# GNN residual-norm kernel: tail of the dense pass reordered around the score combination, early Sqrt activation, edge endpoints held in one tensor, unused names removed

A Trainium2 kernel in raw Bass, reviewed for correctness before it was run.

## The reference

~~~python
import numpy as np
import jax
import jax.numpy as jnp
def _softmax(x, axis=-1):
    return jax.nn.softmax(x, axis=axis)
def _gelu(x):
    return jax.nn.gelu(x, approximate=True)
def _silu(x):
    return jax.nn.silu(x)
def _sigmoid(x):
    return jax.nn.sigmoid(x)
def _layernorm(x, axis=-1, eps=1e-05):
    m = jnp.mean(x, axis=axis, keepdims=True)
    v = jnp.var(x, axis=axis, keepdims=True)
    return (x - m) / jnp.sqrt(v + eps)
def _scatter_add(tgt, idx, src, axis=0):
    return tgt.at[idx].add(src)
def _segment_sum(src, seg, n):
    return jax.ops.segment_sum(src, seg, n)
kernel_name = 'mk_gnn_resnorm_d1_gnn_r64_e32840'
def setup_inputs(seed: int=0):
    np.random.seed(seed)
    _w = jnp.asarray
    def _rec_inputs():
        import jax
        import jax.numpy as jnp
        _gk = jax.random.key(seed)
        x = -0.000202 + 1 * jax.random.normal(jax.random.fold_in(_gk, 1), (100000, 128), jnp.float32)
        src = jax.random.randint(jax.random.fold_in(_gk, 2), (25000,), 0, 100000, jnp.int32)
        dst = jax.random.randint(jax.random.fold_in(_gk, 3), (25000,), 0, 100000, jnp.int32)
        _o = jnp.argsort(dst, stable=True)
        src = src[_o]
        dst = dst[_o]
        edge_attr_64 = -9.77346e-05 + 0.999888 * jax.random.normal(jax.random.fold_in(_gk, 11), (25000, 64), jnp.float32)
        edge_weight1 = jax.random.uniform(jax.random.fold_in(_gk, 13), (25000, 1), jnp.float32, 0.0, 0.999998)
        node_vec1 = jax.random.uniform(jax.random.fold_in(_gk, 14), (100000, 1), jnp.float32, 0.0, 0.999884)
        return (x, src, dst, edge_attr_64, edge_weight1, node_vec1)
    x, src, dst, edge_attr_64, edge_weight1, node_vec1 = _rec_inputs()
    def _L0_gnn_setup():
        import jax, jax.numpy as jnp
        import numpy as np
        N_NODES, N_EDGES = (50000, 12500)
        NODE_DIM, EDGE_DIM, HIDDEN, HEADS = (128, 64, 128, 8)
        HEAD_DIM = HIDDEN // HEADS
        key = jax.random.key(seed)
        ks = jax.random.split(key, 24)
        def lin(k, fan_in, fan_out):
            lim = 1.0 / np.sqrt(fan_in)
            kw, kb = jax.random.split(k)
            W = jax.random.uniform(kw, (fan_in, fan_out), jnp.float32, -lim, lim)
            b = jax.random.uniform(kb, (fan_out,), jnp.float32, -lim, lim)
            return (W, b)
        inp = {}
        inp['nodes'] = jax.random.normal(ks[0], (N_NODES, NODE_DIM), jnp.float32)
        inp['edges'] = jax.random.normal(ks[1], (N_EDGES, EDGE_DIM), jnp.float32)
        inp['edge_index'] = jax.random.randint(ks[2], (2, N_EDGES), 0, N_NODES, jnp.int32)
        inp['conservation_scores'] = jax.random.uniform(ks[3], (N_NODES, 1), jnp.float32)
        inp['distances'] = jax.random.uniform(ks[4], (N_EDGES, 1), jnp.float32)
        inp['Wq'], inp['bq'] = lin(ks[5], NODE_DIM, HIDDEN)
        inp['Wk'], inp['bk'] = lin(ks[6], NODE_DIM, HIDDEN)
        inp['Wv'], inp['bv'] = lin(ks[7], NODE_DIM, HIDDEN)
        inp['We'], inp['be'] = lin(ks[8], EDGE_DIM, HEADS)
        inp['Wc1'], inp['bc1'] = lin(ks[9], 1, 32)
        inp['Wc2'], inp['bc2'] = lin(ks[10], 32, HEADS)
        inp['Wd1'], inp['bd1'] = lin(ks[11], 1, 16)
        inp['Wd2'], inp['bd2'] = lin(ks[12], 16, HEADS)
        inp['Wo'], inp['bo'] = lin(ks[13], HIDDEN, NODE_DIM)
        inp['gamma'] = jnp.ones((NODE_DIM,), jnp.float32)
        inp['beta'] = jnp.zeros((NODE_DIM,), jnp.float32)
        return inp
    _L0_gnn_all = _L0_gnn_setup()
    _L0_gnn_in = {k: v for k, v in _L0_gnn_all.items() if k in ('Wq', 'bq', 'Wk', 'bk', 'Wv', 'bv', 'We', 'be', 'Wc1', 'bc1', 'Wc2', 'bc2', 'Wd1', 'bd1', 'Wd2', 'bd2', 'Wo', 'bo', 'gamma', 'beta')}
    del _L0_gnn_all
    return {'x': x, 'src': src, 'dst': dst, 'edge_attr_64': edge_attr_64, 'edge_weight1': edge_weight1, 'node_vec1': node_vec1, 'L0_gnn_Wq': _L0_gnn_in['Wq'], 'L0_gnn_bq': _L0_gnn_in['bq'], 'L0_gnn_Wk': _L0_gnn_in['Wk'], 'L0_gnn_bk': _L0_gnn_in['bk'], 'L0_gnn_Wv': _L0_gnn_in['Wv'], 'L0_gnn_bv': _L0_gnn_in['bv'], 'L0_gnn_We': _L0_gnn_in['We'], 'L0_gnn_be': _L0_gnn_in['be'], 'L0_gnn_Wc1': _L0_gnn_in['Wc1'], 'L0_gnn_bc1': _L0_gnn_in['bc1'], 'L0_gnn_Wc2': _L0_gnn_in['Wc2'], 'L0_gnn_bc2': _L0_gnn_in['bc2'], 'L0_gnn_Wd1': _L0_gnn_in['Wd1'], 'L0_gnn_bd1': _L0_gnn_in['bd1'], 'L0_gnn_Wd2': _L0_gnn_in['Wd2'], 'L0_gnn_bd2': _L0_gnn_in['bd2'], 'L0_gnn_Wo': _L0_gnn_in['Wo'], 'L0_gnn_bo': _L0_gnn_in['bo'], 'L0_gnn_gamma': _L0_gnn_in['gamma'], 'L0_gnn_beta': _L0_gnn_in['beta']}
def reference(x, src, dst, edge_attr_64, edge_weight1, node_vec1, L0_gnn_Wq, L0_gnn_bq, L0_gnn_Wk, L0_gnn_bk, L0_gnn_Wv, L0_gnn_bv, L0_gnn_We, L0_gnn_be, L0_gnn_Wc1, L0_gnn_bc1, L0_gnn_Wc2, L0_gnn_bc2, L0_gnn_Wd1, L0_gnn_bd1, L0_gnn_Wd2, L0_gnn_bd2, L0_gnn_Wo, L0_gnn_bo, L0_gnn_gamma, L0_gnn_beta):
    import jax
    import jax.numpy as jnp
    def _L0_gnn_ref(nodes, edges, edge_index, conservation_scores, distances, Wq, bq, Wk, bk, Wv, bv, We, be, Wc1, bc1, Wc2, bc2, Wd1, bd1, Wd2, bd2, Wo, bo, gamma, beta):
        import jax, jax.numpy as jnp
        import numpy as np
        N_NODES, N_EDGES = (50000, 12500)
        NODE_DIM, EDGE_DIM, HIDDEN, HEADS = (128, 64, 128, 8)
        HEAD_DIM = HIDDEN // HEADS
        N = nodes.shape[0]
        src, tgt = (edge_index[0], edge_index[1])
        q = (nodes @ Wq + bq).reshape(N, HEADS, HEAD_DIM)
        k = (nodes @ Wk + bk).reshape(N, HEADS, HEAD_DIM)
        v = (nodes @ Wv + bv).reshape(N, HEADS, HEAD_DIM)
        scores = jnp.einsum('ehd,ehd->eh', q[src], k[tgt]) / np.sqrt(HEAD_DIM)
        scores = scores + edges @ We + be
        cons = jax.nn.sigmoid(jax.nn.relu(conservation_scores @ Wc1 + bc1) @ Wc2 + bc2)
        scores = scores * cons[tgt]
        scores = scores + jax.nn.relu(distances @ Wd1 + bd1) @ Wd2 + bd2
        seg_max = jax.ops.segment_max(scores, tgt, num_segments=N)
        w = jnp.exp(scores - seg_max[tgt])
        seg_sum = jax.ops.segment_sum(w, tgt, num_segments=N)
        weights = w / seg_sum[tgt]
        attended = weights[..., None] * v[tgt]
        agg = jax.ops.segment_sum(attended, tgt, num_segments=N).reshape(N, HIDDEN)
        out = agg @ Wo + bo
        x = nodes + out
        mu = jnp.mean(x, axis=-1, keepdims=True)
        var = jnp.var(x, axis=-1, keepdims=True)
        return (x - mu) / jnp.sqrt(var + 1e-05) * gamma + beta
    edge_index = jnp.stack([src, dst])
    x = _layernorm(x + _L0_gnn_ref(x, edge_attr_64, edge_index, node_vec1, edge_weight1, L0_gnn_Wq, L0_gnn_bq, L0_gnn_Wk, L0_gnn_bk, L0_gnn_Wv, L0_gnn_bv, L0_gnn_We, L0_gnn_be, L0_gnn_Wc1, L0_gnn_bc1, L0_gnn_Wc2, L0_gnn_bc2, L0_gnn_Wd1, L0_gnn_bd1, L0_gnn_Wd2, L0_gnn_bd2, L0_gnn_Wo, L0_gnn_bo, L0_gnn_gamma, L0_gnn_beta), axis=-1)
    return x
_drawn_inputs = setup_inputs
def setup_inputs(seed=0):
    import zlib
    import numpy as np
    out = dict(_drawn_inputs(seed))
    spreads = {'L0_gnn_gamma': (1.0, 0.2), 'L0_gnn_beta': (0.0, 0.1)}
    factors = {'edge_attr_64': 64.0,
     'edge_weight1': 64.0,
     'node_vec1': 64.0,
     'L0_gnn_Wq': 64.0,
     'L0_gnn_bq': 64.0,
     'L0_gnn_Wk': 64.0,
     'L0_gnn_bk': 64.0,
     'L0_gnn_bv': 8.0,
     'L0_gnn_We': 64.0,
     'L0_gnn_be': 64.0,
     'L0_gnn_Wc1': 64.0,
     'L0_gnn_bc1': 64.0,
     'L0_gnn_Wc2': 64.0,
     'L0_gnn_bc2': 64.0,
     'L0_gnn_Wd1': 64.0,
     'L0_gnn_bd1': 64.0,
     'L0_gnn_Wd2': 64.0,
     'L0_gnn_bd2': 64.0}
    for name, (base, spread) in spreads.items():
        noise = np.random.default_rng([zlib.crc32(name.encode()), seed]).standard_normal(out[name].shape)
        drawn = base * np.exp(spread * noise) if base else spread * noise
        out[name] = jnp.asarray(drawn.astype(out[name].dtype))
    for name, factor in factors.items():
        out[name] = (out[name] * factor).astype(out[name].dtype)
    return out
~~~

## The kernel before

This version passed the check below.

Parts that the change does not touch are left out, as marked.

~~~python
from contextlib import ExitStack
import concourse.bass as bass
from concourse import mybir
F32 = mybir.dt.float32
BF16 = mybir.dt.bfloat16
I32 = mybir.dt.int32
ALU = mybir.AluOpType
ACT = mybir.ActivationFunctionType
AX = mybir.AxisListType
P = 128
N_NODES = 100000
D = 128
E_DIM = 64
HEADS = 8
HEAD_DIM = D // HEADS
CONS_H = 32
DIST_H = 16
N_EDGES = 25000
TILES = -(-N_EDGES // P)
PAD_EDGES = P * TILES
G = 4
GROUPS = TILES // G
GE = G * P
XN = D + 1
ROWS = 8
DVE_ROWS = (2, 2)
POOL_ROWS = 7
CW = ROWS * D
CHUNK = P * ROWS
FULL_CHUNKS = N_NODES // CHUNK
REST_P = (N_NODES - FULL_CHUNKS * CHUNK) // ROWS
CHUNKS = FULL_CHUNKS + 1
UNROLL = 4
XG_EARLY = 4
SLOTS2 = 8
PEELED = 2
JOINT2 = CHUNKS + 2 - 3
S_PARTS = [0, 2, 14, 22, 29, 35, 40, 45, GROUPS]
EPS = 1e-5
BIG = 3e38
NO_ROW = 131072.0
CONSTS, CONST_COLS = {}, 0
for _name, _rows, _cols in (
        ("Wq", D, D), ("Wk", D, D), ("Wv", D, D), ("Wo", D, D), ("bq", D, 1), ("bk", D, 1),
        ("We2", 2 * E_DIM, 2 * HEADS), ("Wc1s", G, G * CONS_H), ("Wd1s", G, G * DIST_H),
        ("Wc2s", G * CONS_H, G * HEADS), ("Wd2s", G * DIST_H, G * HEADS), ("bc1s", G * CONS_H, 1),
        ("bd1s", G * DIST_H, 1), ("be", P, HEADS), ("bc2", P, HEADS), ("bd2", P, HEADS), ("gamma", P, D),
        ("bo", P, D)):
    CONSTS[_name] = (_rows, _cols, CONST_COLS)
    CONST_COLS += _cols
assert TILES % G == 0 and REST_P * ROWS + FULL_CHUNKS * CHUNK == N_NODES
assert CHUNKS == 2 * GROUPS and GROUPS == 12 * UNROLL + 1 and E_DIM * 2 == P
def after(engine, sem, count):
    if not isinstance(count, int) or count > 0:
        engine.wait_ge(sem, count)
class Memory:
    pass
def gnn_kernel(nc, a, out):
    ctx = ExitStack()
    with ctx:
        m = Memory()
        def sb(name, shape, dt=F32):
            return ctx.enter_context(nc.sbuf_tensor(name, shape, dt))
        def sem(name):
            return ctx.enter_context(nc.semaphore(name))
        ident = sb("ident", [P, P])
        eps = sb("eps", [P, 1])
        ones = sb("ones", [P, P])
        ones_bf = sb("ones_bf", [P, P], BF16)
        consts = sb("consts", [P, CONST_COLS])
        def const(name):
            rows, cols, at = CONSTS[name]
            return consts[0:rows, at:at + cols]
        Wq, Wk, Wv, Wo = (const(n) for n in ("Wq", "Wk", "Wv", "Wo"))
        bq, bk = const("bq"), const("bk")
        head_sel3 = sb("head_sel3", [P, 3 * HEADS])
        head_sel = head_sel3[:, HEADS:2 * HEADS]
        We2 = const("We2")
        Wc1s, Wd1s = const("Wc1s"), const("Wd1s")
        Wc2s, Wd2s = const("Wc2s"), const("Wd2s")
        bc1, bd1 = const("bc1s"), const("bd1s")
        be_b, bc2_b, bd2_b = const("be"), const("bc2"), const("bd2")
        gamma_b, bo_b = const("gamma"), const("bo")
        bias_rows = sb("bias_rows", [P, 3, D], BF16)
        beta_rows, bo_rows, bv_rows = (bias_rows[:, n:n + 1, :].to_broadcast([P, G, D]) for n in range(3))
        src_i = sb("src_i", [P, TILES], I32)
        dst_i = sb("dst_i", [P, TILES], I32)
        dist = sb("dist", [P, TILES])
        dst_f = sb("dst_f", [P, TILES])
        unsorted_p = sb("unsorted_p", [P, 1])
        unsorted_i = sb("unsorted_i", [P, 1], I32)
        same = sb("same", [P, TILES])
        cont = sb("cont", [P, HEADS * TILES + 1])
        in_first = sb("in_first", [P, TILES])
        in_last = sb("in_last", [P, TILES])
        neg_first = sb("neg_first", [P, TILES])
        neg_last = sb("neg_last", [P, TILES])
        link8 = sb("link8", [P, 2, HEADS])
        link_r = sb("link_r", [HEADS, 2, P])
# ... lines 100 to 103 left out
        carry = sb("carry", [P, 2, HEADS])
        rep_f = sb("rep_f", [P, TILES])
        scat_f = sb("scat_f", [P, TILES])
        scat_i = sb("scat_i", [P, TILES], I32)
        x_in = sb("x_in", [P, UNROLL, CW])
        y = sb("y", [P, UNROLL, CW])
        o = sb("o", [P, 2, CW])
        st = sb("st", [P, 2, 2, ROWS, 6])
        tmp = sb("tmp", [P, 2, 5, 2, ROWS])
        norm = sb("norm", [P, 2, 2, 2, ROWS])
        xs = sb("xs", [P, 2, G, D])
        xd = sb("xd", [P, 2, G, XN])
        st1, st2 = st[:, :, 0], st[:, :, 1]
        tmp1, tmp2 = tmp[:, :, :, 0], tmp[:, :, :, 1]
        norm1, norm2 = norm[:, :, :, 0], norm[:, :, :, 1]
        idx = sb("idx", [P, 2, 2, G], I32)
        dist_s = sb("dist_s", [P, 2, G])
        ea = sb("ea", [P, 2, G * E_DIM])
        xsT = sb("xsT", [P, GE])
        xdT = sb("xdT", [P, TILES * P])
        eaT = sb("eaT", [P, 2 * P])
        cdT = sb("cdT", [G, 2 * P])
        qT = sb("qT", [P, GE])
        prod = sb("prod", [P, GE])
        h1 = sb("h1", [G * CONS_H, P])
        h2 = sb("h2", [G * DIST_H, P])
        cons_all = sb("cons_all", [P, HEADS, TILES])
        dist_all = sb("dist_all", [P, HEADS, TILES])
        scores = sb("scores", [P, HEADS, TILES])
        scat_stage = sb("scat_stage", [P, UNROLL, G], I32)
        x_flat = x_in[:, :, :].rearrange("p a b -> p (a b)")
        y_flat = y[:, :, :].rearrange("p a b -> p (a b)")
        o_flat = o[:, :, :].rearrange("p a b -> p (a b)")
        HT = HEADS * TILES
        cont_f = cont[:, 0:HT]
        cont_b = cont[:, 1:HT + 1]
        early = xdT[:, TILES * P - 2560:TILES * P]
        bias_b = early[:, 0:3 * D].rearrange("p (n d) -> p n d", n=3)
# ... lines 142 to 145 left out
        unsorted_t = early[:, 15 * D + 2 * TILES:15 * D + 3 * TILES]
        prev_i = early[:, 15 * D + TILES:15 * D + 2 * TILES].bitcast(I32)
        def heads(ap):
            return ap.rearrange("p (h t) -> p h t", h=HEADS)
# ... lines 150 to 167 left out
        scr_rows = nc.dram_tensor("scr_rows", [P, HEADS + 2, TILES], F32).ap()
        banks = [ctx.enter_context(nc.psum_tensor(f"bank{i}", [P, 2, 512], F32)) for i in range(4)]
# ... lines 170 to 238 left out
        def width(i):
            return REST_P if isinstance(i, int) and i == CHUNKS - 1 else P
        def chunk_rows(t, i):
            w = width(i)
            return t[bass.ds(i * CHUNK, w * ROWS), :].rearrange("(p r) d -> p (r d)", r=ROWS)
        def x_free(i):
            return i - UNROLL + 1
        def steps(engine, step, last, whole, peeled=PEELED, unroll=UNROLL):
            for i in range(peeled * unroll):
                step(i, i // unroll, i % unroll)
            with engine.Fori(peeled, whole) as k:
                for j in range(unroll):
                    step(k * unroll + j, k, j)
            for i in range(whole * unroll, last):
                step(i, i // unroll, i % unroll)
        def there(i, n):
            return not isinstance(i, int) or 0 <= i < n
        def joint(i, n, lag):
            first, second = there(i, n), there(i - lag, n)
            return slice(0 if first else 1, 2 if second else 1) if first or second else None
        def half(k, j):
            return k * (UNROLL // 2) + j // 2
        ea_v = a["edge_attr"].rearrange("(p t) f -> p (t f)", t=TILES)
        block = ctx.enter_context(nc.Block())
        @block.sync
        def _(sp):
            after_none = a["dst"]
            for into, first in ((dst_i[:, :], 1), (prev_i, 0)):
                sp.dma_start(into, after_none[first:first + PAD_EDGES].rearrange("(p t) -> p t", t=TILES))\
                  .then_inc(idx_loaded, 16)
            sp.dma_start(src_i[:, :], a["src"].rearrange("(p t) -> p t", t=TILES)).then_inc(idx_loaded, 16)
            sp.dma_start(dist[:, :], a["edge_weight"].rearrange("(p t) -> p t", t=TILES)).then_inc(idx_loaded, 16)
            def load_x(i, k, j):
                after(sp, x_used, x_free(i))
                w = width(i)
                sp.dma_start(x_in[0:w, j, :], chunk_rows(a["x"], i)).then_inc(x_loaded[j], 16)
            def load_ea(g, s):
                after(sp, turned, g - 1)
                sp.dma_start(ea[:, s, :], ea_v[:, bass.ds(g * (G * E_DIM), G * E_DIM)]).then_inc(ea_loaded[s], 16)
            load_x(0, 0, 0)
            load_ea(0, 0)
            load_x(1, 0, 1)
            def step(i, k, j):
                g = half(k, j)
                if there(i + 2, CHUNKS):
                    load_x(i + 2, k if j < 2 else k + 1, (j + 2) % UNROLL)
                if j % 2 == 0 and there(g + 1, GROUPS):
                    load_ea(g + 1, (j // 2 + 1) % 2)
                if there(i - 3, CHUNKS):
                    sp.wait_ge(out_ready, 2 * i - 4)
                    w = width(i - 3)
                    q = (j - 3) % 2
                    sp.dma_start(chunk_rows(out, i - 3), o[0:w, q, :]).then_inc(out_stored[q], 16)
            steps(sp, step, CHUNKS + 3, CHUNKS // UNROLL - 1)
        @block.gpsimd
        def _(pool):
            pool.memset(ident[:, :], 0.0).then_inc(ident_made, 1)
            pool.memset(head_sel3[:, :], 0.0).then_inc(ident_made, 1)
            pool.wait_ge(ident_made, 2)
            pool.memset(head_sel, float(HEAD_DIM) ** -0.5).then_inc(ident_made, 1)
            pool.wait_ge(ident_made, 3)
            pool.affine_select(out=ident[:, :], in_=ident[:, :], compare_op=ALU.not_equal, fill=1.0,
                               base=0, pattern=[[-1, P]], channel_multiplier=1).then_inc(ident_made, 1)
            pool.affine_select(out=head_sel, in_=head_sel, compare_op=ALU.is_ge, fill=0.0,
                               base=0, pattern=[[-HEAD_DIM, HEADS]], channel_multiplier=1).then_inc(ident_made, 1)
            pool.wait_ge(ident_made, 5)
            pool.affine_select(out=head_sel, in_=head_sel, compare_op=ALU.is_ge, fill=0.0,
                               base=HEAD_DIM - 1, pattern=[[HEAD_DIM, HEADS]], channel_multiplier=-1)\
                .then_inc(ident_made, 1)
            pool.memset(ones[:, :], 1.0)
            pool.memset(eps[:, :], EPS)
            pool.memset(ones_bf[:, :], 1.0).then_inc(ident_made, 1)
            def stage(g, s):
                pool.tensor_copy(idx[:, s, 0, :], src_i[:, bass.ds(g * G, G)])
                pool.tensor_copy(idx[:, s, 1, :], dst_i[:, bass.ds(g * G, G)]).then_inc(idx_staged, 1)
            def gather_src(s):
                for t in range(G):
                    pool.indirect_dma_start(xs[:, s, t, :], None, a["x"],
                                            bass.IndirectOffsetOnAxis(ap=idx[:, s, 0, t:t + 1], axis=0))\
                        .then_inc(gathered[s], 16)
            def gather_dst(s):
                for t in range(G):
                    pool.indirect_dma_start(xd[:, s, t, :], None, a["xn"],
                                            bass.IndirectOffsetOnAxis(ap=idx[:, s, 1, t:t + 1], axis=0))\
                        .then_inc(gathered[s], 16)
            def add_bo(i, k, j):
                pool.wait_ge(x_loaded[j], k * 16 + 16)
                after(pool, z_ready, 2 * x_free(i))
                w = width(i)
                pool.tensor_tensor(
                    y[0:w, j, 0:POOL_ROWS * D].rearrange("p (r d) -> p r d", d=D),
                    x_in[0:w, j, 0:POOL_ROWS * D].rearrange("p (r d) -> p r d", d=D),
                    bo_b[0:w, None, :].to_broadcast([w, POOL_ROWS, D]), ALU.add).then_inc(y_ready, 1)
            pool.wait_ge(idx_loaded, 64)
            stage(0, 0)
            stage(1, 1)
            pool.tensor_copy(dist_s[:, 0, :], dist[:, 0:G]).then_inc(dist_staged, 1)
            pool.wait_ge(idx_staged, 2)
            gather_src(0)
            gather_dst(0)
            pool.wait_ge(consts_loaded, 32)
            def step(i, k, j):
                g = half(k, j)
                s = (j // 2 + 1) % 2
                if j % 2 == 0:
                    if there(g + 1, GROUPS):
                        pool.wait_ge(idx_staged, g + 2)
                        after(pool, turned, g)
                    add_bo(i, k, j)
                    if there(g + 1, GROUPS):
                        pool.tensor_copy(dist_s[:, s, :], dist[:, bass.ds((g + 1) * G, G)]).then_inc(dist_staged, 1)
                        gather_src(s)
                else:
# ... lines 352 to 360 left out
            is_unsorted = pool.value_load(unsorted_i[0:1, 0:1])
            def all_pairs(n, values, into, op, empty, count):
                first = n == 0
                dmas = 48 * n + 48 * P * n
# ... lines 365 to 374 left out
                pool.dma_start(scr_rows[:, 0:HEADS, :], heads(values)).then_inc(all_dma, 16)
                pool.dma_start(scr_rows[:, HEADS, :], dst_f[:, :]).then_inc(all_dma, 16)
                pool.dma_start(scr_rows[:, HEADS + 1, :], edge_no).then_inc(all_dma, 16)
                pool.wait_ge(all_dma, dmas + 48)
# ... lines 379 to 425 left out
            c = 0
            for n, (op, empty) in enumerate([(ALU.max, -BIG), (ALU.add, 0.0)]):
                pool.wait_ge(fast_done, n + 1)
                with pool.If(is_unsorted):
                    for s in range(2):
                        pool.wait_ge(out_stored[s], CHUNKS // 2 * 16)
                    c = all_pairs(n, scores[:, :, :].rearrange("p h t -> p (h t)"), total, op, empty, c)
                pool.sem_inc(reduced, 1)
            def stage_scat(g, j):
                pool.tensor_copy(scat_stage[:, j, :], scat_i[:, bass.ds(g * G, G)]).then_inc(scat_staged, 1)
            for s in range(2):
                pool.wait_ge(out_stored[s], CHUNKS // 2 * 16)
            stage_scat(0, 0)
            def scatter(g, k, j):
# ... lines 440 to 444 left out
                for t in range(G):
                    pool.indirect_dma_start(out, bass.IndirectOffsetOnAxis(ap=scat_stage[:, j, t:t + 1], axis=0),
                                            rows_out[:, j, t * D:(t + 1) * D], None,
                                            bounds_check=N_NODES - 1, oob_is_err=False)\
                        .then_inc(scattered[j], 16)
            steps(pool, scatter, GROUPS, GROUPS // UNROLL)
            for j in range(UNROLL):
                pool.wait_ge(scattered[j], len(range(j, GROUPS, UNROLL)) * 16 * G)
        @block.scalar
        def _(act):
            act.dma_start(consts[:, :], a["consts"]).then_inc(consts_loaded, 16)
            act.dma_start(bias_b, a["biases"].rearrange("p (n d) -> p n d", n=3)).then_inc(consts_loaded, 16)
            act.wait_ge(consts_loaded, 32)
            def normalise(dst, src, norm, w, rows, done):
                for r in range(rows):
                    last = act.activation(dst[0:w, r * D:(r + 1) * D], src[0:w, r * D:(r + 1) * D], ACT.Identity,
                                          scale=norm[0:w, 0, r:r + 1], bias=norm[0:w, 1, r:r + 1])
                last.then_inc(done, 1)
            def deviation(q, which, rows, c):
                act.wait_ge(var_ready, c + 1)
                act.activation(tmp[:, q, 4, which, 0:rows], tmp[:, q, 3, which, 0:rows], ACT.Sqrt,
                               bias=eps[:, 0:1]).then_inc(std_ready, 1)
            def step(i, k, j):
                g = half(k, j)
                which = joint(i, CHUNKS, 2)
                if there(i - 1, CHUNKS + 2):
                    act.wait_ge(norm_ready, i)
                if there(i - 3, CHUNKS):
                    q = (j - 3) % 2
                    after(act, out_stored[q], (half(k, 0) + (j - 3) // 2) * 16)
                    for c in range(2):
                        normalise(o[:, q, c * 512:(c + 1) * 512], z_ps[q][:, c, :],
                                  norm2[:, q, :, c * G:(c + 1) * G], width(i - 3), G, out_ready)
                if there(i - 1, CHUNKS):
                    q = (j - 1) % UNROLL
                    for first, end in ((DVE_ROWS[q % 2], G), (G, ROWS)):
                        normalise(y[:, q, first * D:end * D], y[:, q, first * D:end * D],
                                  norm1[:, q % 2, :, first:end], width(i - 1), end - first, u_ready)
                if which:
                    deviation(j % 2, which, ROWS, i)
                if j % 2 == 0 and there(g, GROUPS):
                    act.wait_ge(turned, g + 1)
                    act.activation(xdT[:, bass.ds(g * GE, GE)], bank_xd, ACT.Copy)
                    act.activation(xsT[:, :], bank_xs, ACT.Copy)
                    act.activation(cdT[:, :], bank_ea[0:G, 2 * P:4 * P], ACT.Copy)
                    after(act, parts_ps, g)
                    act.activation(eaT[:, :], bank_ea[:, 0:2 * P], ACT.Copy).then_inc(turned_kept, 1)
                if j % 2 == 1 and there(g, GROUPS):
                    act.wait_ge(qk_ready, g + 1)
                    act.activation(qT[:, :], bank_xs, ACT.Identity, bias=bq[:, 0:1]).then_inc(q_kept, 1)
                    act.wait_ge(hidden_ps, g + 1)
                    act.activation(h1[:, :], bank_ea[:, 0:P], ACT.Relu, bias=bc1[:, 0:1])
                    act.activation(h2[:, :], bank_ea[0:G * DIST_H, P:2 * P], ACT.Relu, bias=bd1[:, 0:1])\
                        .then_inc(hidden_kept, 1)
            steps(act, step, CHUNKS + 2, CHUNKS // UNROLL - 1)
            act.wait_ge(scores_ready, 3 * GROUPS)
            act.activation(cons_all[:, :, :], cons_all[:, :, :], ACT.Sigmoid).then_inc(sig_ready, 1)
            step(CHUNKS + 2, (CHUNKS + 2) // UNROLL, (CHUNKS + 2) % UNROLL)
            act.wait_ge(shifted, 1)
            flat = scores[:, :, :].rearrange("p h t -> p (h t)")
            act.activation(flat, flat, ACT.Exp).then_inc(exp_ready, 1)
            def step2(s, k, j):
                q = j % 2
                which = joint(s - 3, GROUPS, 2)
                if there(s - 2, GROUPS):
                    act.wait_ge(agg_turned, s - 1)
                    after(act, y2_ready, s - 3)
                    act.activation(aggT[:, q, :], T_ps[q], ACT.Copy).then_inc(aggT_ready, 1)
                if there(s - 6, GROUPS):
                    act.wait_ge(norm_ready, s + JOINT2)
# ... lines 515 to 518 left out
                if there(s, GROUPS):
                    if isinstance(s, int) and s == XG_EARLY:
                        act.wait_ge(S_ready, 1)
                    after(act, xb_ready, s - 7)
                    act.activation(xg[:, j, :], xdT[:, bass.ds(s * GE, GE)], ACT.Copy).then_inc(xg_ready, 1)
                if there(s - 3, GROUPS):
                    act.wait_ge(norm_ready, s + JOINT2 + 1)
                    normalise(u[:, 1 - q, :], Y_ps[1 - q], norm1[:, q, :, :], P, G, u2_ready)
            steps(act, step2, GROUPS + 6, GROUPS // SLOTS2, 1, SLOTS2)
        @block.vector
        def _(dve):
            done = [0]
            def link(ins, s=setup_step):
                done[0] += 1
                ins.then_inc(s, 1)
                dve.wait_ge(s, done[0])
            dve.wait_ge(idx_loaded, 64)
            dve.tensor_copy(dst_f[:, :], dst_i[:, :])
            link(dve.tensor_copy(prev_f[:, :], prev_i[:, :]))
            dve.tensor_tensor(unsorted_t[:, :], prev_f[:, :], dst_f[:, :], ALU.is_gt)
            dve.tensor_tensor(same[:, :], prev_f[:, :], dst_f[:, :], ALU.is_equal)
            dve.tensor_scalar(in_first[:, :], dst_f[:, :], dst_f[:, 0:1], None, ALU.is_equal)
            link(dve.tensor_scalar(in_last[:, :], dst_f[:, :], dst_f[:, TILES - 1:TILES], None, ALU.is_equal))
            dve.tensor_reduce(unsorted_p[:, :], unsorted_t[:, :], AX.X, ALU.add)
            dve.tensor_scalar(neg_first[:, :], in_first[:, :], -1.0, BIG, ALU.add, ALU.mult)
            dve.tensor_scalar(neg_last[:, :], in_last[:, :], -1.0, BIG, ALU.add, ALU.mult)
            same_b = same[:, None, :].to_broadcast([P, HEADS, TILES])
            dve.tensor_copy(heads(cont_f)[:, :, 1:TILES], same_b[:, :, 1:TILES])
            dve.memset(heads(cont_f)[:, :, 0:1], 0.0)
            dve.memset(cont[:, HT:HT + 1], 0.0)
            dve.tensor_copy(link8[:, 0, :], same[:, 0:1].to_broadcast([P, HEADS]))
            dve.tensor_copy(link8[:, 1, :], in_first[:, TILES - 1:TILES].to_broadcast([P, HEADS]))
            link(dve.tensor_scalar(rep_f[:, :], same[:, :], -1.0, 1.0, ALU.mult, ALU.add))
            link(dve.scalar_tensor_tensor(scat_f[:, :], dst_f[:, :], -NO_ROW, rep_f[:, :], ALU.add, ALU.mult))
            link(dve.tensor_scalar(scat_f[:, :], scat_f[:, :], NO_ROW, None, ALU.add))
            link(dve.tensor_copy(scat_i[:, :], scat_f[:, :]))
            dve.memset(mul_r[:, :, :], 0.0).then_inc(masks_made_pe, 1)
            dve.wait_ge(consts_loaded, 32)
            dve.wait_ge(ident_made, 7)
            link(dve.tensor_copy(part_bf[:, 0], bias_b))
            link(dve.tensor_tensor(part_f[:, 0], bias_b, part_bf[:, 0], ALU.subtract))
            link(dve.tensor_copy(part_bf[:, 1], part_f[:, 0]))
            link(dve.tensor_tensor(part_f[:, 1], part_f[:, 0], part_bf[:, 1], ALU.subtract))
            link(dve.tensor_copy(part_bf[:, 2], part_f[:, 1]))
            link(dve.tensor_scalar(part_f[:, 0], part_bf[:, 0], ident[:, 0:1], None, ALU.mult))
            link(dve.scalar_tensor_tensor(part_f[:, 1], part_bf[:, 1], ident[:, 1:2], part_f[:, 0],
                                          ALU.mult, ALU.add))
            link(dve.scalar_tensor_tensor(part_f[:, 0], part_bf[:, 2], ident[:, 2:3], part_f[:, 1],
                                          ALU.mult, ALU.add))
            dve.tensor_copy(bias_rows[:, :, :], part_f[:, 0]).then_inc(bias_split, 1)
            dve.wait_ge(links_turned, 1)
# ... lines 570 to 575 left out
            link(dve.tensor_copy(mul_r[:, 3, 0:P - 1], linked[:, 1:P]))
            link(dve.tensor_scalar(neg_r[:, :, :], mul_r[:, :, :], -1.0, BIG, ALU.add, ALU.mult))
            def variances(q, which, rows, c, last, between):
                last.then_inc(stat, 1)
                between[0]()
                dve.wait_ge(stat, c * 3 + 1)
                even, odd = st[:, q, which, 0:rows, 1:3], st[:, q, which, 0:rows, 4:6]
                two_mean, sq, diff, var = (tmp[:, q, n, which, 0:rows] for n in range(4))
                dve.tensor_tensor(diff, even[:, :, :, 0], odd[:, :, :, 0], ALU.subtract)
                dve.tensor_tensor(tmp[:, q, 0:2, which, 0:rows].rearrange("p n w r -> p w r n"), even, odd, ALU.add)\
                   .then_inc(stat, 1)
                between[1]()
                dve.wait_ge(stat, c * 3 + 2)
                dve.scalar_tensor_tensor(diff, diff, 0.25, diff, ALU.mult, ALU.mult).then_inc(stat, 1)
                between[2]()
                dve.wait_ge(stat, c * 3 + 3)
                dve.scalar_tensor_tensor(var, sq, 1.0 / D, diff, ALU.mult, ALU.add).then_inc(var_ready, 1)
            def factors(q, which, rows, c, between):
                dve.wait_ge(std_ready, c + 1)
                inv, shift = norm[:, q, 0, which, 0:rows], norm[:, q, 1, which, 0:rows]
                dve.reciprocal(inv, tmp[:, q, 4, which, 0:rows]).then_inc(inv_ready, 1)
                between()
                dve.wait_ge(inv_ready, c + 1)
                dve.scalar_tensor_tensor(shift, tmp[:, q, 0, which, 0:rows], -0.5, inv, ALU.mult, ALU.mult)\
                   .then_inc(norm_ready, 1)
            def nothing():
                pass
            def times_gamma(buf, w, rows, done_sem):
                v = buf[0:w, :].rearrange("p (r d) -> p r d", d=D)
                dve.tensor_tensor(v, v, gamma_b[0:w, None, :].to_broadcast([w, rows, D]), ALU.mult)\
                   .then_inc(done_sem, 1)
            def rows_before(k, j):
                return k * (UNROLL // 2 * sum(DVE_ROWS)) + sum(DVE_ROWS[n % 2] for n in range(j))
            def step(i, k, j):
                g = half(k, j)
                q = j % 2
                which = joint(i, CHUNKS, 2)
                if there(i, CHUNKS):
                    w = width(i)
                    dve.wait_ge(x_loaded[j], k * 16 + 16)
                    dve.tensor_tensor(
                        y[0:w, j, POOL_ROWS * D:].rearrange("p (r d) -> p r d", d=D),
                        x_in[0:w, j, POOL_ROWS * D:].rearrange("p (r d) -> p r d", d=D),
                        bo_b[0:w, None, :].to_broadcast([w, ROWS - POOL_ROWS, D]), ALU.add).then_inc(own_y, 1)
                    dve.wait_ge(y_ready, i + 1)
                    for r in range(ROWS):
                        if r == POOL_ROWS:
                            dve.wait_ge(own_y, i + 1)
                        last = dve.bn_stats(st[0:w, q, 0, r, :], y[0:w, j, r * D:(r + 1) * D])
                if there(i - 2, CHUNKS):
                    w = width(i - 2)
                    for r in range(ROWS):
                        if r % G == 0:
                            dve.wait_ge(z_ready, (i - 2) * 2 + r // G + 1)
                        last = dve.bn_stats(st[0:w, q, 1, r, :], z_ps[q][0:w, r // G, r % G * D:(r % G + 1) * D])
                def own_row(r):
                    if there(i - 1, CHUNKS) and r < DVE_ROWS[1 - q]:
                        if r == 0:
                            dve.wait_ge(norm_ready, i)
                        w = width(i - 1)
                        row = y[0:w, (j - 1) % UNROLL, r * D:(r + 1) * D]
                        dve.tensor_scalar(row, row, norm1[0:w, 1 - q, 0, r:r + 1], norm1[0:w, 1 - q, 1, r:r + 1],
                                          ALU.mult, ALU.add).then_inc(rows_normed, 1)
                def own_rest():
                    for r in range(1, max(DVE_ROWS)):
                        own_row(r)
                def scale(c):
                    if there(i - 1, CHUNKS):
                        if c == 0:
                            dve.wait_ge(rows_normed, rows_before(k, j))
                        dve.wait_ge(u_ready, 2 * i - 1 + c)
                        times_gamma(y[:, (j - 1) % UNROLL, c * 512:(c + 1) * 512], width(i - 1), G, ug_ready)
                def edge_part(n):
                    if j % 2 == 0 and there(g - 1, GROUPS):
                        if n == 0:
                            dve.wait_ge(parts_ps, g)
                        into, bias = ((scores, be_b), (cons_all, bc2_b), (dist_all, bd2_b))[n]
                        dve.tensor_tensor(
                            into[:, :, bass.ds(g * G - G, G)],
                            bank_sc[:, n * G * HEADS:(n + 1) * G * HEADS].rearrange("p (t h) -> p h t", h=HEADS),
                            bias[:, :, None].to_broadcast([P, HEADS, G]), ALU.add).then_inc(scores_ready, 1)
                if which:
                    variances(q, which, ROWS, i, last, (lambda: own_row(0), own_rest,
                                                        lambda: edge_part(0)))
                    edge_part(1)
                    scale(0)
                    factors(q, which, ROWS, i, lambda: edge_part(2))
                    scale(1)
                if j % 2 == 1 and there(g, GROUPS):
                    dve.wait_ge(q_kept, g + 1)
                    dve.scalar_tensor_tensor(prod[:, :], bank_xd, bk[:, 0:1], qT[:, :], ALU.add, ALU.mult)\
                       .then_inc(prod_ready, 1)
            steps(dve, step, CHUNKS + 2, CHUNKS // UNROLL - 1)
            done[0] = 0
            link(dve.tensor_scalar(neg, cont[:, :], -1.0, BIG, ALU.add, ALU.mult), soft_step)
            dve.wait_ge(sig_ready, 1)
            link(dve.tensor_tensor(scores[:, :, :], scores[:, :, :], cons_all[:, :, :], ALU.mult), soft_step)
            link(dve.tensor_tensor(scores[:, :, :], scores[:, :, :], dist_all[:, :, :], ALU.add), soft_step)
            flat = scores[:, :, :].rearrange("p h t -> p (h t)")
            def soft(ins):
                link(ins, soft_step)
            def segments(n, masks, op0, op, start, masks_r, comb0, in_masks):
                soft(dve.tensor_tensor_scan(run, masks[0], flat, start, op0, op))
                soft(dve.tensor_tensor_scan(total[:, ::-1], masks[1][:, ::-1], run[:, ::-1], 0.0, op0, ALU.max))
                dve.sem_inc(edges_out, 1)
                dve.wait_ge(edges_turned, n + 1)
                first_r, last_r = bank_sc[0:HEADS, 0:P], bank_sc[0:HEADS, P:2 * P]
                dve.tensor_tensor(edge_r[:, 0, 1:P], last_r[:, 0:P - 1], masks_r[:, 2, 1:P], comb0)
                dve.tensor_tensor(edge_r[:, 1, 0:P - 1], first_r[:, 1:P], masks_r[:, 3, 0:P - 1], comb0)
                dve.memset(edge_r[:, 0, 0:1], start)
# ... lines 686 to 699 left out
                dve.wait_ge(reduced, n + 1)
            segments(0, (neg_f, neg_b), ALU.add, ALU.max, -BIG, neg_r, ALU.add, (neg_first, neg_last))
            dve.tensor_tensor(flat, flat, total, ALU.subtract).then_inc(shifted, 1)
            dve.wait_ge(exp_ready, 1)
            segments(1, (cont_f, cont_b), ALU.mult, ALU.add, 0.0, mul_r, ALU.mult, (in_first, in_last))
            def shares(part):
                cols = slice(S_PARTS[part] * G, S_PARTS[part + 1] * G)
# ... lines 707 to 710 left out
            def step2(s, k, j):
# ... lines 712 to 726 left out
                def add_x():
                    if there(s - 4, GROUPS):
                        if isinstance(s, int) and s == 4:
                            for n in range(2):
                                dve.wait_ge(out_stored[n], CHUNKS // 2 * 16)
                        after(dve, scattered[slot], (k * 2 + (j - 4) // UNROLL) * (16 * G))
                        dve.wait_ge(ug2_ready, s - 3)
                        dve.wait_ge(xb_ready, s - 3)
                        dve.tensor_tensor(rows_out[:, slot, :], u[:, q, :], XB_ps[q], ALU.add).then_inc(z2_ready, 1)
                def weigh():
                    if there(s - 1, GROUPS):
                        dve.wait_ge(v_ready, s)
                        after(dve, agg_turned, s - 2)
                        S = scores[:, :, bass.ds((s - 1) * G, G)].rearrange("p h t -> p t h")
# ... lines 741 to 755 left out
        def _(pe):
            pe.wait_ge(ident_made, 7)
            pe.wait_ge(masks_made_pe, 1)
            pe.transpose(bank_sc[0:HEADS, 0:P], link8[:, 0, :], ident[:, :])
# ... lines 760 to 776 left out
            def dense_z(i, j):
                w = width(i)
                for c in range(2):
                    pe.wait_ge(ug_ready, 2 * i + c + 1)
                    pe.matmul(z_ps[j % 2][0:w, c, :], ident[0:w, 0:w], y[0:w, j, c * 512:(c + 1) * 512],
                              start=False, stop=True).then_inc(z_ready, 1)
            def step(i, k, j):
                g = half(k, j)
                s = j // 2
# ... lines 786 to 828 left out
            for n in range(2):
# ... lines 830 to 836 left out
                last.then_inc(carries_turned, 1)
            def add_bias(into, rows):
                return pe.matmul(by_tile(into), ones_bf[:, :], rows, start=False, stop=True, skip_group_check=True)
            def product(into, turned_rows, weights, first, turn=False):
                for t in range(G):
                    pe.matmul(into[:, t * P:(t + 1) * P], turned_rows[:, t * P:(t + 1) * P], weights,
# ... lines 843 to 867 left out
def kernel(**inputs):
# ... lines 869 to 904 left out
    for name, v in data.items():
        v = _np.ascontiguousarray(v)
        arrays[f"in_{name}_dram"] = v
        args[name] = nc.dram_tensor(f"in_{name}_dram", v.shape, _mybir.dt.from_np(v.dtype), kind="ExternalInput").ap()
    out = nc.dram_tensor("out_0_dram", (N_NODES, D), _mybir.dt.float32, kind="ExternalOutput").ap()
# ... lines 910 to 913 left out
~~~

## The change

The change shortens the hand-over from the dense layernorm pass to the edge softmax. ScalarE runs the Sigmoid right after chunk step 98, and VectorE combines the scores inside step 99, between the variance and the reciprocal, while ScalarE finishes the last chunks. A one-column Sqrt at the start brings in the activation table before the first real deviation. Source and destination indices share one `[P, 2, TILES]` tensor, so one GpSimd copy stages both for each group.

~~~diff
--- before.py
+++ after.py
@@ -52,14 +52,11 @@
 assert CHUNKS == 2 * GROUPS and GROUPS == 12 * UNROLL + 1 and E_DIM * 2 == P
 def after(engine, sem, count):
     if not isinstance(count, int) or count > 0:
         engine.wait_ge(sem, count)
-class Memory:
-    pass
 def gnn_kernel(nc, a, out):
     ctx = ExitStack()
     with ctx:
-        m = Memory()
         def sb(name, shape, dt=F32):
             return ctx.enter_context(nc.sbuf_tensor(name, shape, dt))
         def sem(name):
             return ctx.enter_context(nc.semaphore(name))
@@ -82,10 +79,10 @@
         be_b, bc2_b, bd2_b = const("be"), const("bc2"), const("bd2")
         gamma_b, bo_b = const("gamma"), const("bo")
         bias_rows = sb("bias_rows", [P, 3, D], BF16)
         beta_rows, bo_rows, bv_rows = (bias_rows[:, n:n + 1, :].to_broadcast([P, G, D]) for n in range(3))
-        src_i = sb("src_i", [P, TILES], I32)
-        dst_i = sb("dst_i", [P, TILES], I32)
+        ends_i = sb("ends_i", [P, 2, TILES], I32)
+        src_i, dst_i = ends_i[:, 0, :], ends_i[:, 1, :]
         dist = sb("dist", [P, TILES])
         dst_f = sb("dst_f", [P, TILES])
         unsorted_p = sb("unsorted_p", [P, 1])
         unsorted_i = sb("unsorted_i", [P, 1], I32)
@@ -112,10 +109,8 @@
         tmp = sb("tmp", [P, 2, 5, 2, ROWS])
         norm = sb("norm", [P, 2, 2, 2, ROWS])
         xs = sb("xs", [P, 2, G, D])
         xd = sb("xd", [P, 2, G, XN])
-        st1, st2 = st[:, :, 0], st[:, :, 1]
-        tmp1, tmp2 = tmp[:, :, :, 0], tmp[:, :, :, 1]
         norm1, norm2 = norm[:, :, :, 0], norm[:, :, :, 1]
         idx = sb("idx", [P, 2, 2, G], I32)
         dist_s = sb("dist_s", [P, 2, G])
         ea = sb("ea", [P, 2, G * E_DIM])
@@ -262,12 +257,12 @@
         block = ctx.enter_context(nc.Block())
         @block.sync
         def _(sp):
             after_none = a["dst"]
-            for into, first in ((dst_i[:, :], 1), (prev_i, 0)):
+            for into, first in ((dst_i, 1), (prev_i, 0)):
                 sp.dma_start(into, after_none[first:first + PAD_EDGES].rearrange("(p t) -> p t", t=TILES))\
                   .then_inc(idx_loaded, 16)
-            sp.dma_start(src_i[:, :], a["src"].rearrange("(p t) -> p t", t=TILES)).then_inc(idx_loaded, 16)
+            sp.dma_start(src_i, a["src"].rearrange("(p t) -> p t", t=TILES)).then_inc(idx_loaded, 16)
             sp.dma_start(dist[:, :], a["edge_weight"].rearrange("(p t) -> p t", t=TILES)).then_inc(idx_loaded, 16)
             def load_x(i, k, j):
                 after(sp, x_used, x_free(i))
                 w = width(i)
@@ -308,10 +303,9 @@
             pool.memset(ones[:, :], 1.0)
             pool.memset(eps[:, :], EPS)
             pool.memset(ones_bf[:, :], 1.0).then_inc(ident_made, 1)
             def stage(g, s):
-                pool.tensor_copy(idx[:, s, 0, :], src_i[:, bass.ds(g * G, G)])
-                pool.tensor_copy(idx[:, s, 1, :], dst_i[:, bass.ds(g * G, G)]).then_inc(idx_staged, 1)
+                pool.tensor_copy(idx[:, s, :, :], ends_i[:, :, bass.ds(g * G, G)]).then_inc(idx_staged, 1)
             def gather_src(s):
                 for t in range(G):
                     pool.indirect_dma_start(xs[:, s, t, :], None, a["x"],
                                             bass.IndirectOffsetOnAxis(ap=idx[:, s, 0, t:t + 1], axis=0))\
@@ -454,8 +448,10 @@
         def _(act):
             act.dma_start(consts[:, :], a["consts"]).then_inc(consts_loaded, 16)
             act.dma_start(bias_b, a["biases"].rearrange("p (n d) -> p n d", n=3)).then_inc(consts_loaded, 16)
             act.wait_ge(consts_loaded, 32)
+            act.wait_ge(ident_made, 7)
+            act.activation(tmp[:, 0, 4, 1, 0:1], eps[:, 0:1], ACT.Sqrt)
             def normalise(dst, src, norm, w, rows, done):
                 for r in range(rows):
                     last = act.activation(dst[0:w, r * D:(r + 1) * D], src[0:w, r * D:(r + 1) * D], ACT.Identity,
                                           scale=norm[0:w, 0, r:r + 1], bias=norm[0:w, 1, r:r + 1])
@@ -495,12 +491,13 @@
                     act.wait_ge(hidden_ps, g + 1)
                     act.activation(h1[:, :], bank_ea[:, 0:P], ACT.Relu, bias=bc1[:, 0:1])
                     act.activation(h2[:, :], bank_ea[0:G * DIST_H, P:2 * P], ACT.Relu, bias=bd1[:, 0:1])\
                         .then_inc(hidden_kept, 1)
-            steps(act, step, CHUNKS + 2, CHUNKS // UNROLL - 1)
+            steps(act, step, CHUNKS + 1, CHUNKS // UNROLL - 1)
             act.wait_ge(scores_ready, 3 * GROUPS)
             act.activation(cons_all[:, :, :], cons_all[:, :, :], ACT.Sigmoid).then_inc(sig_ready, 1)
-            step(CHUNKS + 2, (CHUNKS + 2) // UNROLL, (CHUNKS + 2) % UNROLL)
+            for i in range(CHUNKS + 1, CHUNKS + 3):
+                step(i, i // UNROLL, i % UNROLL)
             act.wait_ge(shifted, 1)
             flat = scores[:, :, :].rearrange("p h t -> p (h t)")
             act.activation(flat, flat, ACT.Exp).then_inc(exp_ready, 1)
             def step2(s, k, j):
@@ -532,9 +529,9 @@
                 done[0] += 1
                 ins.then_inc(s, 1)
                 dve.wait_ge(s, done[0])
             dve.wait_ge(idx_loaded, 64)
-            dve.tensor_copy(dst_f[:, :], dst_i[:, :])
+            dve.tensor_copy(dst_f[:, :], dst_i)
             link(dve.tensor_copy(prev_f[:, :], prev_i[:, :]))
             dve.tensor_tensor(unsorted_t[:, :], prev_f[:, :], dst_f[:, :], ALU.is_gt)
             dve.tensor_tensor(same[:, :], prev_f[:, :], dst_f[:, :], ALU.is_equal)
             dve.tensor_scalar(in_first[:, :], dst_f[:, :], dst_f[:, 0:1], None, ALU.is_equal)
@@ -605,8 +602,14 @@
                 dve.tensor_tensor(v, v, gamma_b[0:w, None, :].to_broadcast([w, rows, D]), ALU.mult)\
                    .then_inc(done_sem, 1)
             def rows_before(k, j):
                 return k * (UNROLL // 2 * sum(DVE_ROWS)) + sum(DVE_ROWS[n % 2] for n in range(j))
+            def combine_scores():
+                done[0] = 0
+                link(dve.tensor_scalar(neg, cont[:, :], -1.0, BIG, ALU.add, ALU.mult), soft_step)
+                dve.wait_ge(sig_ready, 1)
+                link(dve.tensor_tensor(scores[:, :, :], scores[:, :, :], cons_all[:, :, :], ALU.mult), soft_step)
+                link(dve.tensor_tensor(scores[:, :, :], scores[:, :, :], dist_all[:, :, :], ALU.add), soft_step)
             def step(i, k, j):
                 g = half(k, j)
                 q = j % 2
                 which = joint(i, CHUNKS, 2)
@@ -658,20 +661,17 @@
                     variances(q, which, ROWS, i, last, (lambda: own_row(0), own_rest,
                                                         lambda: edge_part(0)))
                     edge_part(1)
                     scale(0)
+                    if isinstance(i, int) and i == CHUNKS + 1:
+                        combine_scores()
                     factors(q, which, ROWS, i, lambda: edge_part(2))
                     scale(1)
                 if j % 2 == 1 and there(g, GROUPS):
                     dve.wait_ge(q_kept, g + 1)
                     dve.scalar_tensor_tensor(prod[:, :], bank_xd, bk[:, 0:1], qT[:, :], ALU.add, ALU.mult)\
                        .then_inc(prod_ready, 1)
             steps(dve, step, CHUNKS + 2, CHUNKS // UNROLL - 1)
-            done[0] = 0
-            link(dve.tensor_scalar(neg, cont[:, :], -1.0, BIG, ALU.add, ALU.mult), soft_step)
-            dve.wait_ge(sig_ready, 1)
-            link(dve.tensor_tensor(scores[:, :, :], scores[:, :, :], cons_all[:, :, :], ALU.mult), soft_step)
-            link(dve.tensor_tensor(scores[:, :, :], scores[:, :, :], dist_all[:, :, :], ALU.add), soft_step)
             flat = scores[:, :, :].rearrange("p h t -> p (h t)")
             def soft(ins):
                 link(ins, soft_step)
             def segments(n, masks, op0, op, start, masks_r, comb0, in_masks):
~~~

## The check

The check is the build for the chip, then a run in the instruction-level simulator with its race detector on. The run must end, and the outputs must be finite and agree with the reference within bounds. The ways it can end:

A. it passes
B. a data race: two accesses to the same memory (SBUF, PSUM or DRAM) that nothing orders, a PSUM bank conflict among them
C. a semaphore race: a wait that different increments can meet, or an increment or clear that is not ordered with a wait and can change what the wait sees
D. deadlock or hang: instructions wait on each other for ever, whether the build finds the cycle, the simulator stops, or the run times out
E. NaN or inf turns up in an output or on the way
F. wrong values: finite, but they differ from the reference by more than the check allows
G. a read of memory that was never written or still holds another tile's data, or an access out of bounds
H. the build refuses the kernel: no space, an operand or instruction that the hardware rules do not allow, or a check of the builder such as low-precision accumulation
I. the chip stops the program with an error

## The review, before the run

Sizes: TILES = 196, GROUPS = 49, CHUNKS = 98. `steps(..., 23)` peels i = 0..7, loops k = 2..22, and unrolls from i = 92 with plain integers.

**Deadlock at the new tail (riskiest).** ScalarE now runs steps 0..98, waits `scores_ready >= 147`, runs Sigmoid, then runs steps 99 and 100.
- The last three `scores_ready` increments come from VectorE step 98 (k = 24, j = 2, g = 49, group 48). `edge_part(2)` sits inside `factors(98)`, behind `std_ready >= 99`, which ScalarE's step 98 supplies.
- `parts_ps >= 49` needs ScalarE's copies from steps 96 and 97 only.
- VectorE step 99 needs `z_ready` 196. That rests on `ug_ready` 196 from VectorE step 98 and on `z_ps[1]` being freed by ScalarE step 98 (chunk 95).
- `var_ready` reaches 100 in `variances`, before `combine_scores()`. ScalarE step 99 can therefore finish its deviation, and `factors(99)` gets `std_ready` 100.
- ScalarE step 99 produces only chunk 96's two `out_ready` and `std_ready` 100. Nothing visible ahead of the Sigmoid waits on either. No cycle.

**Trip counts.** `range(CHUNKS + 1, CHUNKS + 3)` gives 99 (k 24, j 3) and 100 (k 25, j 0), each once, with the same arguments as before. `out_ready` still ends at 196 for SP. `combine_scores` is guarded by `isinstance(i, int) and i == CHUNKS + 1`, so it is emitted once. `which` there is `slice(1, 2)`, which is truthy. It resets `done[0]` and leaves it at 3 on `soft_step`. No `link` falls between it and the first `soft`, so the counts continue as before.

**scores, cons_all, dist_all.** VectorE writes them, then `scores_ready` 147, Sigmoid, `sig_ready`, and VectorE's products. The `sig_ready` wait also proves VectorE's own writes have landed. No edge part follows, since step 99 has odd j.

**neg (least trust).** Its definition is not shown and it probably overlays `x_in` or `y`. It is now written before the wait on `std_ready` 100.
- By then VectorE has waited `z_ready` 196, so TensorE's reads of `y` and its earlier reads for the same output are done.
- `y_ready` 98, `own_y`, `x_loaded`, `u_ready` 196 and `rows_normed` were waited too.
- What the old place added was ScalarE step 99, which touches `o`, `z_ps`, `norm2` and `tmp`. An overlay on `o` would already have raced with step 100 and the stores in the passing version.

**PSUM reuse.** `segments(0)` still follows `factors(99)`, so `edges_out` still implies that ScalarE has read `z_ps[0]`. Phase-two waits on ScalarE come after step 100 in its program.

**Early Sqrt.**
- `eps` is written before the GpSimd memset that brings `ident_made` to 7. The same in-order cover already served `deviation` through VectorE's wait.
- It writes `tmp[:, 0, 4, 1, 0:1]`, offset 72 in the row. VectorE's slots 0..3 end at 63, and the step-0 deviation covers 64..71.
- The first overlap is the step-2 deviation, ordered through `std_ready`, `factors` and `norm_ready`.
- The result is sqrt(1e-5), finite and never used. The missing bias matches the existing Sigmoid and Exp calls.

**ends_i.** `idx[:, s, :, :]` and `ends_i[:, :, bass.ds(g * G, G)]` are both `[P, 2, G]` int32, half 0 source and half 1 destination, as the gathers read them. `idx_staged` still rises by one per group. `idx_loaded >= 64` covers all loads. A dynamic slice on the third dimension is already used on `scores`. Total SBUF use is unchanged.

**Removed names.** `Memory`, `m`, `st1`, `st2`, `tmp1` and `tmp2` have no use in the lines shown, and `norm1` and `norm2` stay. A use in an omitted line would stop the build; this remains a small risk.

**Numerics.** The operations and their order on the scores are the same.

Chances: A 91%, B 3%, C 1%, D 2%, E 0.5%, F 1%, G 0.5%, H 1%, I 0%.

Forecast: A

## The result

The version passed the check.

## Which parts matter

Each of these was run through the same check:

- the change without its part at lines 266 to 313 (from `for into, first in ((dst_i[:, :], 1), (prev_i, 0)):`) of the kernel before: passed the check
- the change without its part at lines 458 to 502 (from `def normalise(dst, src, norm, w, rows, done):`) of the kernel before: passed the check

## Why

The version passed, so no run shows a fault. Two further runs each put one part back, and both passed. The slips below are reasoned from the code and not run.

**The new ScalarE tail.** ScalarE runs steps 0 to 98, then `act.wait_ge(scores_ready, 3 * GROUPS)`, the Sigmoid, then steps 99 and 100.
- The wait needs 147. VectorE's step 98 has k = 24, j = 2 and g = 49, so it adds the three increments for group 48.
- The third comes from `factors(q, which, ROWS, i, lambda: edge_part(2))`, behind `dve.wait_ge(std_ready, c + 1)`, here 99. ScalarE's step 98 has already issued that deviation.
- Slip (not run): with the Sigmoid one step earlier, `scores_ready` would stop at 146 at the latest. ScalarE would stand at 147 before its step 98, and VectorE would wait for ScalarE's step 98.

**`combine_scores()` inside VectorE's step 99.** It stands after `variances`, which issues `var_ready` 100, and before `factors`, which raises `norm_ready` to 100.
- VectorE waits there on `sig_ready`. ScalarE's Sigmoid stands before its step 100, which needs `norm_ready` 100, so the wait is met.
- Slip (not run): with the Sigmoid after step 100, ScalarE would wait for `norm_ready` 100 while VectorE, which reaches `combine_scores()` before `factors`, waited for `sig_ready`.
- The run without lines 458 to 502 restored ScalarE's old tail, steps 0 to 99 before the Sigmoid, and dropped the early Sqrt. It passed. There ScalarE's step 99 needs `var_ready` 100, which VectorE issues before the combination. Thus VectorE's move does not depend on ScalarE's move.

**The scores.** VectorE's edge parts write `scores`, `cons_all` and `dist_all`. The Sigmoid follows `scores_ready` 147, and the products follow `dve.wait_ge(sig_ready, 1)`. Step 99 has odd j, so `edge_part` writes nothing more. `done[0] = 0` moved together with its three links, and no other `link` falls before `soft`, so `soft_step` goes on from 3.

**The early Sqrt.** `act.wait_ge(ident_made, 7)` is met by the seventh increment, on the `ones_bf` memset, which GpSimd issues after the `eps` memset.
- `tmp[:, 0, 4, 1, 0:1]` is element 72 of its row. VectorE's q = 0 slots take 0 to 63 and step 0's deviation 64 to 71. Step 2's deviation overwrites the word.
- It increments nothing. One extra `std_ready` (not run) would let each `factors` read a deviation one step too early.

**The joined index tensor.** `idx[:, s, :, :]` and `ends_i[:, :, bass.ds(g * G, G)]` are both `[P, 2, G]`, source first, and `idx_staged` still rises once per call. The run without lines 266 to 313 kept the two old copies and the old loads on the new views, and it passed. So the single copy and the pair both pass the check here.

**What stays open.** The definition of `neg` is among the lines not printed. Its write now comes before the wait for `std_ready` 100. The pass under the race detector says that nothing unordered touched those bytes in this run; it does not show which buffer, if any, they share. No run shows whether the kernel became faster.

## On a chip

A simulator pass says nothing of the time saved: the new order puts step 99's Sqrt after the Sigmoid, and by the Trainium skill's page "ScalarE: Activation LUTs" each switch to a different table set costs about 2.66 µs, so the gain must be measured. That `eps` has landed when ScalarE first reads it rests, in the code, on a later GpSimd memset carrying the increment; nothing shown tests that on a chip.

## The review in hindsight

The forecast was right. The deciding step was tracing the last three `scores_ready` increments to "`edge_part(2)` sits inside `factors(98)`, behind `std_ready >= 99`, which ScalarE's step 98 supplies". That shows why the Sigmoid may stand after step 98 and no earlier. The review's point that `var_ready` reaches 100 before `combine_scores()` is true, but with the new tail the Sigmoid does not wait for it. It is what the old tail needs, where step 99 comes before the Sigmoid, and the run with that tail passed.

The weakest place was `neg`: "probably overlays `x_in` or `y`" is a guess, since its definition is not printed. The review marked it as the least trusted place and listed which waits already hold there, which was the most the code allowed. The pass supports the result of that argument, not the guess about the overlay.

## What to carry to other kernels

When work moves to an earlier place on two engines, list each wait in the moved code and find the exact step on the other engine that issues the last increment it needs, including increments tucked into callbacks. Then look at what the moved code now precedes, and check that everything the other engine needs in order to reach its increment is issued before the new wait. A warm-up instruction should write a word that is overwritten before it is used, and should leave every counted semaphore alone.
